# Shared score trees: the adds split between GpSimd and VectorE, with a new completion semaphore

A Trainium2 kernel in raw Bass, reviewed for correctness before it was run.

## The reference

~~~python
import numpy as np
import jax
import jax.numpy as jnp
def _softmax(x, axis=-1):
    return jax.nn.softmax(x, axis=axis)
def _gelu(x):
    return jax.nn.gelu(x, approximate=True)
def _silu(x):
    return jax.nn.silu(x)
def _sigmoid(x):
    return jax.nn.sigmoid(x)
def _layernorm(x, axis=-1, eps=1e-05):
    m = jnp.mean(x, axis=axis, keepdims=True)
    v = jnp.var(x, axis=axis, keepdims=True)
    return (x - m) / jnp.sqrt(v + eps)
def _scatter_add(tgt, idx, src, axis=0):
    return tgt.at[idx].add(src)
def _segment_sum(src, seg, n):
    return jax.ops.segment_sum(src, seg, n)
kernel_name = 'mk_vit_tower_d1_tok_img256_r4_9e0397'
def setup_inputs(seed: int=0):
    np.random.seed(seed)
    _w = jnp.asarray
    def _rec_inputs():
        import jax
        import jax.numpy as jnp
        _rk = jax.random.key(seed)
        x = -0.00040386 + 0.999972 * jax.random.normal(jax.random.fold_in(_rk, 1), (64, 128, 64, 3), jnp.float32)
        return x
    x = _rec_inputs()
    def _L0_tok_setup():
        import jax, jax.numpy as jnp
        import numpy as np
        B, T, J, LAT = (128, 128, 64, 64)
        EPS = 1e-05
        def layernorm(x, g, b):
            m = jnp.mean(x, axis=-1, keepdims=True)
            v = jnp.var(x, axis=-1, keepdims=True)
            return (x - m) * jax.lax.rsqrt(v + EPS) * g + b
        def conv2d(x, w, b, pad):
            y = jax.lax.conv_general_dilated(x, w, window_strides=(1, 1), padding=pad, dimension_numbers=('NCHW', 'OIHW', 'NCHW'))
            return y + b[None, :, None, None]
        key = jax.random.key(seed)
        ks = jax.random.split(key, 10)
        s = 0.02
        return {'x': jax.random.normal(ks[0], (B, T, J, 3), dtype=jnp.float32), 'ln0_g': jnp.ones((J * 3,), jnp.float32), 'ln0_b': jnp.zeros((J * 3,), jnp.float32), 'ln1_g': jnp.ones((J * 2,), jnp.float32), 'ln1_b': jnp.zeros((J * 2,), jnp.float32), 'conv1_w': jax.random.normal(ks[1], (T, T, 5, 3), jnp.float32) * s, 'conv1_b': jnp.zeros((T,), jnp.float32), 'conv2_w': jax.random.normal(ks[2], (T, T, 5, 2), jnp.float32) * s, 'conv2_b': jnp.zeros((T,), jnp.float32), 'conv3_w': jax.random.normal(ks[3], (2 * T, T, 5, 2), jnp.float32) * s, 'conv3_b': jnp.zeros((2 * T,), jnp.float32), 'out_w': jax.random.normal(ks[4], (2 * J, LAT), jnp.float32) * s, 'out_b': jnp.zeros((LAT,), jnp.float32)}
    _L0_tok_all = _L0_tok_setup()
    _L0_tok_in = {k: v for k, v in _L0_tok_all.items() if k in ('ln0_g', 'ln0_b', 'ln1_g', 'ln1_b', 'conv1_w', 'conv1_b', 'conv2_w', 'conv2_b', 'conv3_w', 'conv3_b', 'out_w', 'out_b')}
    del _L0_tok_all
    def _L0_attn_setup():
        import jax, jax.numpy as jnp
        import numpy as np
        D_MODEL = 64
        N_HEAD = 8
        def _l1_scores(q, k):
            scale = 1.0 / np.sqrt(q.shape[-1]).astype(np.float32)
            q_sbhw = q.transpose(1, 0, 2, 3)
            def one_query(qs):
                return -jnp.sum(jnp.abs(qs[:, None, :, :] - k), axis=-1) * scale
            s = jax.lax.map(one_query, q_sbhw)
            return s.transpose(1, 0, 2, 3)
        key = jax.random.key(seed)
        ks = jax.random.split(key, 3)
        b, t = (4, 250)
        x = jax.random.normal(ks[0], (b, t, D_MODEL), jnp.float32)
        wqv_w = 0.005 * jax.random.normal(ks[1], (3 * N_HEAD * D_MODEL, D_MODEL), jnp.float32)
        wqv_b = jnp.zeros((3 * N_HEAD * D_MODEL,), jnp.float32)
        wk = 0.005 * jnp.ones((N_HEAD, D_MODEL), jnp.float32)
        fanin_w = 0.005 * jax.random.normal(ks[2], (D_MODEL, D_MODEL), jnp.float32)
        fanin_b = jnp.zeros((D_MODEL,), jnp.float32)
        return dict(x=x, wqv_w=wqv_w, wqv_b=wqv_b, wk=wk, fanin_w=fanin_w, fanin_b=fanin_b)
    _L0_attn_all = _L0_attn_setup()
    _L0_attn_in = {k: v for k, v in _L0_attn_all.items() if k in ('wqv_w', 'wqv_b', 'wk', 'fanin_w', 'fanin_b')}
    del _L0_attn_all
    def _L0_ffn_setup():
        import jax, jax.numpy as jnp
        import numpy as np
        B, K, D = (128, 16, 64)
        E = 32
        H = int(D * 0.25)
        key = jax.random.key(seed)
        ks = jax.random.split(key, 7)
        d_rs = D ** (-0.5)
        h_rs = H ** (-0.5)
        x = jax.random.normal(ks[0], (B, K, D), dtype=jnp.float32)
        router_w = jax.random.uniform(ks[1], (E, D), jnp.float32, -d_rs, d_rs)
        router_b = jax.random.uniform(ks[2], (E,), jnp.float32, -d_rs, d_rs)
        W1 = jax.random.uniform(ks[3], (E, D, H), jnp.float32, -h_rs, h_rs)
        b1 = jax.random.uniform(ks[4], (E, H), jnp.float32, -h_rs, h_rs)
        W2 = jax.random.uniform(ks[5], (E, H, D), jnp.float32, -d_rs, d_rs)
        b2 = jax.random.uniform(ks[6], (E, D), jnp.float32, -d_rs, d_rs)
        return {'x': x, 'router_w': router_w, 'router_b': router_b, 'W1': W1, 'b1': b1, 'W2': W2, 'b2': b2}
    _L0_ffn_all = _L0_ffn_setup()
    _L0_ffn_in = {k: v for k, v in _L0_ffn_all.items() if k in ('router_w', 'router_b', 'W1', 'b1', 'W2', 'b2')}
    del _L0_ffn_all
    return {'x': x, 'L0_tok_ln0_g': _L0_tok_in['ln0_g'], 'L0_tok_ln0_b': _L0_tok_in['ln0_b'], 'L0_tok_ln1_g': _L0_tok_in['ln1_g'], 'L0_tok_ln1_b': _L0_tok_in['ln1_b'], 'L0_tok_conv1_w': _L0_tok_in['conv1_w'], 'L0_tok_conv1_b': _L0_tok_in['conv1_b'], 'L0_tok_conv2_w': _L0_tok_in['conv2_w'], 'L0_tok_conv2_b': _L0_tok_in['conv2_b'], 'L0_tok_conv3_w': _L0_tok_in['conv3_w'], 'L0_tok_conv3_b': _L0_tok_in['conv3_b'], 'L0_tok_out_w': _L0_tok_in['out_w'], 'L0_tok_out_b': _L0_tok_in['out_b'], 'L0_attn_wqv_w': _L0_attn_in['wqv_w'], 'L0_attn_wqv_b': _L0_attn_in['wqv_b'], 'L0_attn_wk': _L0_attn_in['wk'], 'L0_attn_fanin_w': _L0_attn_in['fanin_w'], 'L0_attn_fanin_b': _L0_attn_in['fanin_b'], 'L0_ffn_router_w': _L0_ffn_in['router_w'], 'L0_ffn_router_b': _L0_ffn_in['router_b'], 'L0_ffn_W1': _L0_ffn_in['W1'], 'L0_ffn_b1': _L0_ffn_in['b1'], 'L0_ffn_W2': _L0_ffn_in['W2'], 'L0_ffn_b2': _L0_ffn_in['b2']}
def reference(x, L0_tok_ln0_g, L0_tok_ln0_b, L0_tok_ln1_g, L0_tok_ln1_b, L0_tok_conv1_w, L0_tok_conv1_b, L0_tok_conv2_w, L0_tok_conv2_b, L0_tok_conv3_w, L0_tok_conv3_b, L0_tok_out_w, L0_tok_out_b, L0_attn_wqv_w, L0_attn_wqv_b, L0_attn_wk, L0_attn_fanin_w, L0_attn_fanin_b, L0_ffn_router_w, L0_ffn_router_b, L0_ffn_W1, L0_ffn_b1, L0_ffn_W2, L0_ffn_b2):
    import jax
    import jax.numpy as jnp
    def _L0_tok_ref(x, ln0_g, ln0_b, ln1_g, ln1_b, conv1_w, conv1_b, conv2_w, conv2_b, conv3_w, conv3_b, out_w, out_b):
        import jax, jax.numpy as jnp
        import numpy as np
        B, T, J, LAT = (128, 128, 64, 64)
        EPS = 1e-05
        def layernorm(x, g, b):
            m = jnp.mean(x, axis=-1, keepdims=True)
            v = jnp.var(x, axis=-1, keepdims=True)
            return (x - m) * jax.lax.rsqrt(v + EPS) * g + b
        def conv2d(x, w, b, pad):
            y = jax.lax.conv_general_dilated(x, w, window_strides=(1, 1), padding=pad, dimension_numbers=('NCHW', 'OIHW', 'NCHW'))
            return y + b[None, :, None, None]
        b, t, j, d = x.shape
        h = layernorm(x.reshape(b, t, j * 3), ln0_g, ln0_b).reshape(b, t, j, 3)
        h = jax.nn.relu(conv2d(h, conv1_w, conv1_b, ((2, 2), (1, 1))))
        h = layernorm(h.reshape(b, t, j * 3), ln0_g, ln0_b).reshape(b, t, j, 3)
        h = jax.nn.relu(conv2d(h, conv2_w, conv2_b, ((2, 2), (0, 0))))
        h = layernorm(h.reshape(b, t, j * 2), ln1_g, ln1_b).reshape(b, t, j, 2)
        h = jax.nn.relu(conv2d(h, conv3_w, conv3_b, ((2, 2), (0, 0))))
        h = h.reshape(b, 2 * t, j)
        res = jnp.concatenate([h[:, :t, :], h[:, t:, :]], axis=2)
        res = layernorm(res, ln1_g, ln1_b)
        return res @ out_w + out_b
    def _L0_attn_ref(x, wqv_w, wqv_b, wk, fanin_w, fanin_b):
        import jax, jax.numpy as jnp
        import numpy as np
        D_MODEL = 64
        N_HEAD = 8
        def _l1_scores(q, k):
            scale = 1.0 / np.sqrt(q.shape[-1]).astype(np.float32)
            q_sbhw = q.transpose(1, 0, 2, 3)
            def one_query(qs):
                return -jnp.sum(jnp.abs(qs[:, None, :, :] - k), axis=-1) * scale
            s = jax.lax.map(one_query, q_sbhw)
            return s.transpose(1, 0, 2, 3)
        b, t, d = x.shape
        h = N_HEAD
        v = (x @ wqv_w.T + wqv_b).reshape(b, t, 3 * h, d)
        q, vf, vb = (v[:, :, :h], v[:, :, h:2 * h], v[:, :, 2 * h:])
        k = x[:, :, None, :] * wk[None, None]
        a = _l1_scores(q, k)
        a = jnp.concatenate([a, jnp.zeros((b, 1, t, h), a.dtype)], axis=1)
        a = jax.nn.softmax(a, axis=1)[:, :t]
        bf = jnp.einsum('bsdh,bshw->bdhw', a, vf)
        bb = jnp.einsum('bdsh,bshw->bdhw', a, vb)
        o = (bf + bb).sum(axis=2).reshape(b, t, d)
        y = o * jax.nn.sigmoid(1.702 * o)
        y = y @ fanin_w.T + fanin_b
        return x + y
    def _L0_ffn_ref(x, router_w, router_b, W1, b1, W2, b2):
        import jax, jax.numpy as jnp
        import numpy as np
        B, K, D = (128, 16, 64)
        E = 32
        H = int(D * 0.25)
        xf = x.reshape(-1, D)
        logits = xf @ router_w.T + router_b
        idx = jnp.argmax(logits, axis=-1)
        w1t = jnp.take(W1, idx, axis=0)
        h = jnp.einsum('nd,ndh->nh', xf, w1t) + jnp.take(b1, idx, axis=0)
        h = jax.nn.relu(h)
        w2t = jnp.take(W2, idx, axis=0)
        out = jnp.einsum('nh,nhd->nd', h, w2t) + jnp.take(b2, idx, axis=0)
        out = jax.nn.relu(out)
        return out.reshape(x.shape)
    h = _L0_tok_ref(x, L0_tok_ln0_g, L0_tok_ln0_b, L0_tok_ln1_g, L0_tok_ln1_b, L0_tok_conv1_w, L0_tok_conv1_b, L0_tok_conv2_w, L0_tok_conv2_b, L0_tok_conv3_w, L0_tok_conv3_b, L0_tok_out_w, L0_tok_out_b)
    h = h + _L0_attn_ref(_layernorm(h, axis=-1), L0_attn_wqv_w, L0_attn_wqv_b, L0_attn_wk, L0_attn_fanin_w, L0_attn_fanin_b)
    h = h + _L0_ffn_ref(_layernorm(h, axis=-1), L0_ffn_router_w, L0_ffn_router_b, L0_ffn_W1, L0_ffn_b1, L0_ffn_W2, L0_ffn_b2)
    return h
_drawn_inputs = setup_inputs
def setup_inputs(seed=0):
    import zlib
    import numpy as np
    out = dict(_drawn_inputs(seed))
    spreads = {'L0_tok_ln0_g': (1.0, 0.2),
     'L0_tok_ln0_b': (0.0, 0.1),
     'L0_tok_ln1_g': (1.0, 0.2),
     'L0_tok_ln1_b': (0.0, 0.1),
     'L0_tok_conv1_b': (0.0, 0.1),
     'L0_tok_conv2_b': (0.0, 0.1),
     'L0_tok_conv3_b': (0.0, 0.1),
     'L0_tok_out_b': (0.0, 0.1),
     'L0_attn_wqv_b': (0.0, 0.685),
     'L0_attn_wk': (0.004999999888241291, 0.6),
     'L0_attn_fanin_b': (0.0, 0.1)}
    factors = {'L0_attn_wqv_w': 8.0, 'L0_attn_fanin_w': 5.469, 'L0_ffn_b1': 4.026}
    for name, (base, spread) in spreads.items():
        noise = np.random.default_rng([zlib.crc32(name.encode()), seed]).standard_normal(out[name].shape)
        drawn = base * np.exp(spread * noise) if base else spread * noise
        out[name] = jnp.asarray(drawn.astype(out[name].dtype))
    for name, factor in factors.items():
        out[name] = (out[name] * factor).astype(out[name].dtype)
    return out
~~~

## The kernel before

This version passed the check below.

Parts that the change does not touch are left out, as marked.

~~~python
from contextlib import ExitStack
import concourse.bass as bass
from concourse import mybir
F32 = mybir.dt.float32
BF16 = mybir.dt.bfloat16
ALU = mybir.AluOpType
ACT = mybir.ActivationFunctionType
AX = mybir.AxisListType
T = 128
J = 64
LAT = 64
HEADS = 8
HW = HEADS * LAT
E, HID = 32, 16
EPS = 1e-5
SB = 16
CHUNKS = T // SB
RING = 4
SLOTS = 2 * CHUNKS * HEADS
NOT_CHOSEN = -1e30
SHARED = [(2, 5), (3, 5), (2, 5), (1, 5), (2, 5), (1, 5), (2, 5), (0, 2, 4, 6),
          (), (1, 5), (2, 5), (1, 5), (2, 5), (1, 4, 5, 6), (2, 5), (0, 2, 4, 6)]
assert len(SHARED) == 2 * CHUNKS and all(len(x) % 2 == 0 and HEADS - 1 not in x for x in SHARED)
A_PAIR = sum(len(x) for x in SHARED)
TREES = A_PAIR // 2
D_PAIR = SLOTS - A_PAIR
PLACES = 3
GROUPS = 3
assert TREES % GROUPS == 0
LEVELS = 6
def shared(slot):
    return slot % HEADS in SHARED[slot // HEADS]
D_BEFORE = [sum(not shared(x) for x in range(s)) for s in range(SLOTS + 1)]
A_BEFORE = [sum(shared(x) for x in range(s)) for s in range(SLOTS + 1)]
class Steps:
    def __init__(self, names):
        self.names = names.split()
    def after(self, n, name):
        return n * len(self.names) + (self.names.index(name) + 1)
TOK_PE = Steps("conv1 conv2 conv3 turn out")
TOK_ACT = Steps("relu1 relu2 relu3a relu3b turned")
LN = "stat{0}0 stat{0}1 wait{0} aggr{0}0 aggr{0}1 eps{0} "
LN_APPLY = "gain{0}0 gain{0}1 shift{0}0 shift{0}1 "
TOK_DVE = Steps("".join(LN.format(x) + LN_APPLY.format(x) for x in "abc") + LN.format("d") + "norm0 norm1 h")
TOK_POOL = Steps("rstda rstdb rstdc rstdd")
NORM_DVE = Steps("stat0 stat1 wait aggr0 aggr1 eps x0 x1")
NORM_POOL = Steps("rstd hx")
NORM_PE = Steps("turn")
NORM_ACT = Steps("turned0 turned")
HAND_ACT = Steps("xT hx")
K_POOL = Steps("k rest1 part3")
K_ACT = Steps("part1 part2 kTa kTb")
K_PE = Steps("kTa kTb")
Q_PE = Steps("q")
Q_ACT = Steps("qpart1 qpart2")
Q_DVE = Steps("qrest1")
Q_POOL = Steps("qpart3")
AT_PE = Steps("vf vb turna turnb pv")
AT_ACT = Steps("vf vb exp0 exp1 exp2 exp3 exp4 exp5 exp6 exp7 scale0 scale1 scale2 scale3 scale4 scale5 scale6 scale7 turneda turnedb half tanh")
AT_DVE = Steps("den rden sum gate")
EX_PE = Steps("fan turn route turnoh hida hidb out back")
EX_DVE = Steps("h2 stat0 stat1 wait aggr0 aggr1 eps x0 x1 max eq rev max2 noh result")
EX_POOL = Steps("rstd")
EX_ACT = Steps("turned0 turned noh oh relua relub relu0 relu")
def spread(slot, at, length, count):
    return [n for n in range(count) if at + n * length // count == slot]
KQ_AT = dict(k=0, part1=11, rest1=12, part2=24, part3=25, kTa=44, kTb=46, q=10, qpart1=11, qrest1=14,
             qpart2=16, qpart3=16)
AT_AT = dict(vf=2, vb=3, exp=8, exp_len=9, den=19, scale=19, scale_len=7, turna=25, turnb=27, pv=30, pv_len=8,
             half=36, sum=37, tanh=43, gate=41)
SECOND = 66
EX_AT = dict(fan=43, h2=42, rstd=47, x=50, turn=52, route=55, pick=56, turnoh=58, hida=60, hidb=63, out=65, back=72)
NORM_AT = dict(stat=19, rstd=20, x=30, turn=42, hx=53)
HAND_AT = dict(xT=31, hx=46)
TOK_AT = dict(a=2, conv1=14, len1=15, b=35, conv2=46, len2=10, c=58, conv3=70, len3=22, d=91, turn=103,
              out=104, root=0, gap=9)
def vit_tower(nc, a, out):
    PAIRS = a["x"].shape[0] // 2
    x_v = a["x"].rearrange("b t f -> t b f")
    out_v = out.rearrange("b t w -> t b w")
    with ExitStack() as ctx:
        def sb(name, shape, dt=F32):
            return ctx.enter_context(nc.sbuf_tensor(name, shape, dt))
        def sem(name):
            return ctx.enter_context(nc.semaphore(name))
# ... lines 86 to 133 left out
        kparts = sb("kparts", [T, HEADS, 2, 3, 32], BF16)
        kT = sb("kT", [T, 2, HEADS, 2, T], BF16)
        qrest = sb("qrest", [T, HW])
        qparts = sb("qparts", [T, 2, 3, HW], BF16)
        flat = sb("flat", [T, RING, SB, HW], BF16)
        absd = sb("absd", [T, GROUPS, 2, 2, SB, 32])
        S = sb("S", [T, 2, HEADS, T])
        P = sb("P", [T, HEADS, 2, T])
        den = sb("den", [T, HEADS])
        den1 = sb("den1", [T, HEADS])
        rden = sb("rden", [T, HEADS])
        v = sb("v", [T, HEADS, 2, LAT])
        o_half = sb("o_half", [T, T])
        o = sb("o", [T, T])
# ... lines 148 to 160 left out
        result = sb("result", [T, 2, LAT])
        psU = ctx.enter_context(nc.psum_tensor("psU", [T, PLACES, 2, SB, 32], F32))
        psC = ctx.enter_context(nc.psum_tensor("psC", [T, 512], F32))
        psZ = ctx.enter_context(nc.psum_tensor("psZ", [T, 512], F32))
        psZb = psZ[:, :].bitcast(BF16)
        loaded_first = sem("loaded_first")
        loaded = sem("loaded")
        ready = sem("ready")
        filled = sem("filled")
        zeroed = sem("zeroed")
        x_in = sem("x_in")
        stored = sem("stored")
        flat_in = [sem(f"flat_in{n}") for n in range(RING)]
        d_made = sem("d_made")
        d_done = sem("d_done")
        a_made = sem("a_made")
        a_abs = sem("a_abs")
        a_tree = sem("a_tree")
        tok_pe, tok_act, tok_dve, tok_pool = (sem("tok_" + e) for e in ("pe", "act", "dve", "pool"))
        norm_pe, norm_act, norm_dve, norm_pool = (sem("norm_" + e) for e in ("pe", "act", "dve", "pool"))
        hand_act = sem("hand_act")
        keys_pe, keys_act, keys_pool = (sem("keys_" + e) for e in ("pe", "act", "pool"))
        queries_pe, queries_act, queries_dve, queries_pool = (sem("queries_" + e) for e in ("pe", "act", "dve", "pool"))
        at_pe, at_act, at_dve = (sem("at_" + e) for e in ("pe", "act", "dve"))
        ex_pe, ex_act, ex_dve, ex_pool = (sem("ex_" + e) for e in ("pe", "act", "dve", "pool"))
        first = [(ident, a["ident"]), (ln0g, a["ln0g"]), (ln0b, a["ln0b"]), (w1, a["w1"]), (b1, a["b1"])]
        weights = [
            (w2, a["w2"]), (b2, a["b2"]), (ln1g, a["ln1g"]), (ln1b, a["ln1b"]), (w3, a["w3"]), (b3, a["b3"]),
            (ln1g_col, a["ln1g_col"]), (ln1b_col, a["ln1b_col"]), (wout, a["wout"]), (bout, a["bout"]),
            (wk, a["wk"]), (rank, a["rank"]), (we2, a["we2"]),
        ]
        parts_of = [
            (wqv[0:65, :], a["wqv"]), (wfan[0:65, :], a["wfan"]), (wroute[0:65, :], a["wroute"]),
            (we1[0:65, :], a["we1"]), (we1[96:128, :], a["shut"]), (be2[0:E, :], a["be2"]),
        ]
        READY = 15
        FIRST = 16 * len(first)
        LOADED = 16 * (len(weights) + len(parts_of))
        block = ctx.enter_context(nc.Block())
        def program(eng, prologue, iteration, epilogue):
            prologue()
            iteration(0, late=False)
            with eng.Fori(1, PAIRS - 2) as i:
                iteration(i)
            iteration(PAIRS - 2, tokens=False)
            iteration(PAIRS - 1, tokens=False, ahead=False)
            epilogue()
        @block.sync
        def _(sp):
            sp.dma_start(xin[:, :, :], x_v[:, 0:2, :]).then_inc(x_in, 16)
            for dst, src in first:
                sp.dma_start(dst[:], src).then_inc(loaded_first, 16)
            for dst, src in weights:
                sp.dma_start(dst[:], src).then_inc(loaded, 16)
            sp.wait_ge(zeroed, 1)
            for dst, src in parts_of:
                sp.dma_start(dst, src).then_inc(loaded, 16)
            def load_x(p):
                sp.wait_ge(tok_dve, TOK_DVE.after(p - 1, "gaina1"))
                sp.dma_start(xin[:, :, :], x_v[:, bass.ds(2 * p, 2), :]).then_inc(x_in, 16)
            def load_flat(batch, b, c):
                for part in range(3):
                    sp.dma_start(flat[96 + part:97 + part, c % RING, :, :],
                                 qparts[SB * c:SB * c + SB, b, part, :]).then_inc(flat_in[c % RING], 16)
            def store(p):
                sp.wait_ge(ex_dve, EX_DVE.after(p, "result"))
                sp.dma_start(out_v[:, bass.ds(2 * p, 2), :], result[:, :, :]).then_inc(stored, 16)
            def prologue():
                load_x(1)
                sp.wait_ge(queries_pool, Q_POOL.after(0, "qpart3"))
                for c in range(RING):
                    load_flat(0, 0, c)
            def iteration(i, late=True, tokens=True, ahead=True):
                if tokens:
                    load_x(i + 2)
                for j in range(2 * CHUNKS):
                    c = j + RING
                    if c < 2 * CHUNKS or ahead:
                        sp.wait_ge(d_made, D_PAIR * i + D_BEFORE[HEADS * (j + 1)])
                        load_flat(2 * i + c // CHUNKS, c // CHUNKS % 2, c % CHUNKS)
                    if j == 10 and late:
                        store(i - 1)
            def epilogue():
                store(PAIRS - 1)
                sp.wait_ge(stored, 16 * PAIRS)
            program(sp, prologue, iteration, epilogue)
        @block.tensor
        def _(pe):
# ... lines 249 to 253 left out
            def unit(i, slot):
# ... lines 255 to 259 left out
                if hd == 0:
                    pe.wait_ge(flat_in[c % RING], 48 * (4 * i + (slot // HEADS) // RING + 1))
                if slot % 64 == 64 - RING * HEADS and not (isinstance(i, int) and 2 * i + b + 1 == 2 * PAIRS):
                    pe.wait_ge(queries_pool, Q_POOL.after(2 * i + b + 1, "qpart3"))
# ... lines 264 to 269 left out
                elif shared(before):
                    pe.wait_ge(a_abs, A_PAIR * j + A_BEFORE[before + 1])
                else:
                    pe.wait_ge(d_done, D_PAIR * j + D_BEFORE[before + 1])
# ... lines 274 to 347 left out
            def attend(p, b, slot):
# ... lines 349 to 356 left out
                for n, name in enumerate(("turna", "turnb")):
                    if slot == AT_AT[name]:
                        take_bank(at_act, AT_ACT.after(g, ("turneda", "turnedb")[n]))
                        pe.wait_ge(at_act, AT_ACT.after(g, ("scale3", "scale7")[n]))
                        for m in range(4):
                            mm = nc.tensor.transpose(psZ[:, m * T:m * T + T], P[:, 4 * n + m, 0, :], ident[:, :])
                        mm.then_inc(at_pe, 1)
                for n in spread(slot, AT_AT["pv"], AT_AT["pv_len"], HEADS):
                    if n == 0:
                        take_bank(at_dve, AT_DVE.after(g, "sum"))
                        pe.wait_ge(at_act, AT_ACT.after(g, "turnedb"))
                    mm = nc.tensor.matmul(psZ[:, 0:2 * T], v[:, n, :, :].rearrange("p a w -> p (a w)"),
                                          P[:, n, :, :].rearrange("p a t -> p (a t)"),
# ... lines 370 to 414 left out
            def prologue():
                pe.wait_ge(loaded_first, FIRST)
                pe.wait_ge(ready, READY)
                for s in range(SLOTS):
                    if s == TOK_AT["conv2"]:
                        pe.wait_ge(loaded, LOADED)
                    tok(0, s)
                for s in range(SLOTS):
                    norm(0, s)
                    kq(0, 0, s - SECOND)
                    tok(1, s)
            def iteration(i, late=True, tokens=True, ahead=True):
                if not isinstance(i, int) or i > 0:
                    if KQ_AT["kTb"] > AT_AT["pv"]:
                        bank[0] = (keys_act, K_ACT.after(2 * i, "kTb"))
                    else:
                        bank[0] = (at_dve, AT_DVE.after(2 * i - 2, "sum"))
                for s in range(SLOTS):
                    unit(i, s)
                    if late:
                        attend(i - 1, 1, s)
                    kq(i, 1, s)
                    if late:
                        experts(i - 1, s)
                    if ahead:
                        norm(i + 1, s)
                    attend(i, 0, s - SECOND)
                    if ahead:
                        kq(i + 1, 0, s - SECOND)
                    if tokens:
                        tok(i + 2, s)
            def epilogue():
                for s in range(SLOTS):
                    attend(PAIRS - 1, 1, s)
                    experts(PAIRS - 1, s)
            program(pe, prologue, iteration, epilogue)
        @block.scalar
        def _(act):
            def unit(i, slot):
                if not shared(slot):
                    return
                n = A_BEFORE[slot]
                act.wait_ge(a_made, A_PAIR * i + n + 1)
                if n % 2 == 0 and not (isinstance(i, int) and i == 0 and n < 2 * GROUPS):
                    act.wait_ge(a_tree, LEVELS * (TREES * i + n // 2 - (GROUPS - 1)))
                nc.scalar.activation(absd[:, n // 2 % GROUPS, n % 2], psU[:, slot % PLACES], ACT.Abs).then_inc(a_abs, 1)
            def tok(p, slot):
                if slot == TOK_AT["conv1"] + TOK_AT["len1"]:
                    act.wait_ge(tok_pe, TOK_PE.after(p, "conv1"))
                    nc.scalar.activation(y1[:, :, :], psC[:, 0:6 * J].rearrange("p (b f) -> p b f", b=2), ACT.Relu,
                                         bias=b1[:, 0:1]).then_inc(tok_act, 1)
                if slot == TOK_AT["conv2"] + TOK_AT["len2"]:
                    act.wait_ge(tok_pe, TOK_PE.after(p, "conv2"))
                    nc.scalar.activation(y2[:, :, :], psC[:, 0:4 * J].rearrange("p (b f) -> p b f", b=2), ACT.Relu,
                                         bias=b2[:, 0:1]).then_inc(tok_act, 1)
                if slot == TOK_AT["conv3"] + TOK_AT["len3"]:
                    act.wait_ge(tok_pe, TOK_PE.after(p, "conv3"))
                    for hf in range(2):
                        nc.scalar.activation(res[:, :, hf * J:hf * J + J],
                                             psC[:, hf * T:hf * T + T].rearrange("p (b j) -> p b j", b=2), ACT.Relu,
                                             bias=b3[:, hf:hf + 1]).then_inc(tok_act, 1)
                if slot == TOK_AT["turn"] + 1:
                    act.wait_ge(tok_pe, TOK_PE.after(p, "turn"))
# ... lines 478 to 480 left out
            def norm(p, slot):
                if slot == NORM_AT["turn"] + 1:
                    act.wait_ge(norm_pe, NORM_PE.after(p, "turn"))
                    if not (isinstance(p, int) and p == 0):
                        act.wait_ge(hand_act, HAND_ACT.after(p - 1, "xT"))
                    for b in range(2):
                        nc.scalar.activation(x1T[0:LAT, b * T:b * T + T], psZ[b * LAT:b * LAT + LAT, 0:T],
                                             ACT.Copy).then_inc(norm_act, 1)
            def hand(p, slot):
                if slot == HAND_AT["xT"]:
                    if not (isinstance(p, int) and p == 0):
                        act.wait_ge(at_pe, AT_PE.after(2 * p - 1, "vb"))
                    act.wait_ge(norm_act, NORM_ACT.after(p, "turned"))
                    nc.scalar.activation(x1T_late[0:LAT, :], x1T[0:LAT, :], ACT.Copy).then_inc(hand_act, 1)
                if slot == HAND_AT["hx"]:
                    if not (isinstance(p, int) and p == 0):
                        act.wait_ge(ex_dve, EX_DVE.after(p - 1, "h2"))
                    act.wait_ge(norm_pool, NORM_POOL.after(p, "hx"))
                    nc.scalar.activation(hx_late[:, :, :], hx[:, :, :], ACT.Copy).then_inc(hand_act, 1)
            def kq(p, b, slot):
# ... lines 501 to 507 left out
                for n, name in enumerate(("kTa", "kTb")):
                    if slot == KQ_AT[name] + 1:
                        act.wait_ge(keys_pe, K_PE.after(g, name))
                        if not (isinstance(p, int) and p == 0):
                            act.wait_ge(d_made, D_PAIR * (p - 1) + D_BEFORE[64 * (b + 1)])
                        nc.scalar.activation(kT[0:96, b, 4 * n:4 * n + 4, :, :].rearrange("p h a t -> p (h a t)"),
                                             psZb[0:96, 0:8 * T], ACT.Copy).then_inc(keys_act, 1)
                if slot == KQ_AT["qpart1"]:
                    act.wait_ge(queries_pe, Q_PE.after(g, "q"))
                    if not (isinstance(p, int) and p == 0):
                        act.wait_ge(flat_in[RING - 1], 48 * (4 * (p - 1) + 2 * b + 2))
                        act.wait_ge(flat_in[RING - 2], 48 * (4 * (p - 1) + 2 * b + 2))
                        act.wait_ge(flat_in[RING - 3], 48 * (4 * (p - 1) + 2 * b + 2))
                        act.wait_ge(flat_in[RING - 4], 48 * (4 * (p - 1) + 2 * b + 2))
                    nc.scalar.activation(qparts[:, b, 0, :], psZ[:, :], ACT.Copy).then_inc(queries_act, 1)
                if slot == KQ_AT["qpart2"]:
                    act.wait_ge(queries_dve, Q_DVE.after(g, "qrest1"))
                    nc.scalar.activation(qparts[:, b, 1, :], qrest[:, :], ACT.Copy).then_inc(queries_act, 1)
            def attend(p, b, slot):
                g = 2 * p + b
                for n, name in enumerate(("vf", "vb")):
                    if slot == AT_AT[name] + 1:
                        act.wait_ge(at_pe, AT_PE.after(g, name))
                        nc.scalar.activation(v[:, :, 1 - n, :], psZ[:, :].rearrange("p (h w) -> p h w", h=HEADS),
                                             ACT.Copy).then_inc(at_act, 1)
                for n in spread(slot, AT_AT["exp"], AT_AT["exp_len"], HEADS):
                    if n == 0:
                        act.wait_ge(d_done, D_PAIR * p + D_BEFORE[64 * (b + 1)])
                        act.wait_ge(a_tree, LEVELS * (TREES * p + A_BEFORE[64 * (b + 1)] // 2))
                    nc.scalar.activation(P[:, n, 0, :], S[:, b, n, :], ACT.Exp, scale=-1.0 / 8.0,
                                         accum_out=den[:, n:n + 1]).then_inc(at_act, 1)
                for n in spread(slot, AT_AT["scale"], AT_AT["scale_len"], HEADS):
                    if n == 0:
                        act.wait_ge(at_dve, AT_DVE.after(g, "rden"))
                    nc.scalar.activation(P[:, n, 0, :], P[:, n, 0, :], ACT.Copy, scale=rden[:, n:n + 1]).then_inc(at_act, 1)
                for n, name in enumerate(("turna", "turnb")):
                    if slot == AT_AT[name] + 1:
                        act.wait_ge(at_pe, AT_PE.after(g, name))
                        nc.scalar.activation(P[:, 4 * n:4 * n + 4, 1, :],
                                             psZ[:, :].rearrange("p (h t) -> p h t", h=4), ACT.Copy).then_inc(at_act, 1)
                if slot == AT_AT["half"]:
                    act.wait_ge(at_pe, AT_PE.after(g, "pv"))
                    if not (isinstance(g, int) and g == 0):
                        act.wait_ge(at_dve, AT_DVE.after(g - 1, "sum"))
                    nc.scalar.activation(o_half[0:LAT, :], psZ[LAT:2 * LAT, T:2 * T], ACT.Copy).then_inc(at_act, 1)
                if slot == AT_AT["tanh"]:
                    act.wait_ge(at_dve, AT_DVE.after(g, "sum"))
                    nc.scalar.activation(th[0:LAT, :], o[0:LAT, :], ACT.Tanh, scale=0.851).then_inc(at_act, 1)
            def experts(p, slot):
                if slot == EX_AT["turn"] + 1:
# ... lines 558 to 576 left out
            def prologue():
                act.wait_ge(loaded_first, FIRST)
                act.wait_ge(ready, READY)
                for s in range(SLOTS):
                    if s == TOK_AT["conv2"]:
                        act.wait_ge(loaded, LOADED)
                    tok(0, s)
                for s in range(SLOTS):
                    norm(0, s)
                    kq(0, 0, s - SECOND)
                    tok(1, s)
            def iteration(i, late=True, tokens=True, ahead=True):
                for s in range(SLOTS):
                    unit(i, s)
                    if late:
                        attend(i - 1, 1, s)
                    kq(i, 1, s)
                    if late:
                        experts(i - 1, s)
                    hand(i, s)
# ... lines 597 to 603 left out
            def epilogue():
                for s in range(SLOTS):
                    attend(PAIRS - 1, 1, s)
                    experts(PAIRS - 1, s)
            program(act, prologue, iteration, epilogue)
        @block.vector
        def _(dve):
            def unit(i, slot):
                if shared(slot):
                    return
                b, c, hd = slot // 64, slot // HEADS % CHUNKS, slot % HEADS
                n = D_BEFORE[slot]
                if slot % 64 == 0 and not (isinstance(i, int) and i == 0):
                    dve.wait_ge(at_act, AT_ACT.after(2 * i + b - 2, "exp7"))
                dve.wait_ge(d_made, D_PAIR * i + n + 1)
                nc.vector.tensor_reduce(S[:, b, hd, SB * c:SB * c + SB],
                                        psU[:, slot % PLACES].rearrange("p a s w -> p s a w"), AX.XY, ALU.add,
                                        apply_absolute_value=True).then_inc(d_done, 1)
            def stats(x, name, sm, after):
                for b in range(2):
                    nc.vector.bn_stats(st[name][:, b, :], x[:, b, :]).then_inc(sm, 1)
                dve.wait_ge(sm, after("stat1"))
                nc.vector.memset(spare[:, :], 0.0).then_inc(sm, 1)
                for b in range(2):
                    nc.vector.bn_aggr(mv[name][:, b, :], st[name][:, b, :]).then_inc(sm, 1)
                dve.wait_ge(sm, after("aggr1"))
                nc.vector.tensor_scalar_add(ve[name][:, :], mv[name][:, :, 1], EPS).then_inc(sm, 1)
            def affine(x, name, g, bb, dst, n, p):
                for b in range(2):
                    nc.vector.scalar_tensor_tensor(lt[:, b, 0:n], x[:, b, :], mv[name][:, b, 0:1], g[:, :],
                                                   ALU.subtract, ALU.mult).then_inc(tok_dve, 1)
                dve.wait_ge(tok_pool, TOK_POOL.after(p, "rstd" + name))
                for b in range(2):
                    dve.wait_ge(tok_dve, TOK_DVE.after(p, f"gain{name}{b}"))
                    nc.vector.scalar_tensor_tensor(dst[:, b, 2:2 + J, :].rearrange("p j w -> p (j w)"),
                                                   lt[:, b, 0:n], rstd[name][:, b:b + 1], bb[:, :],
                                                   ALU.mult, ALU.add).then_inc(tok_dve, 1)
            def tok(p, slot):
                def after(name):
                    return lambda s: TOK_DVE.after(p, s[:-1] + name + s[-1])
                if slot == TOK_AT["a"]:
                    dve.wait_ge(x_in, 16 * (p + 1))
                    if not (isinstance(p, int) and p == 0):
                        dve.wait_ge(tok_dve, TOK_DVE.after(p - 1, "h"))
                    stats(xin, "a", tok_dve, after("a"))
# ... lines 649 to 668 left out
                if slot == TOK_AT["out"] + 1:
# ... lines 670 to 672 left out
                    nc.vector.tensor_tensor(h[:, :, :], psC[:, 0:2 * LAT].rearrange("p (b w) -> p b w", b=2),
                                            bout[:, :, :], ALU.add).then_inc(tok_dve, 1)
            def norm(p, slot):
                if slot == NORM_AT["stat"]:
# ... lines 677 to 693 left out
            def attend(p, b, slot):
                g = 2 * p + b
                if slot == AT_AT["den"]:
                    dve.wait_ge(at_act, AT_ACT.after(g, "exp7"))
                    nc.vector.tensor_scalar_add(den1[:, :], den[:, :], 1.0).then_inc(at_dve, 1)
                    dve.wait_ge(at_dve, AT_DVE.after(g, "den"))
                    nc.vector.reciprocal(rden[:, :], den1[:, :]).then_inc(at_dve, 1)
                if slot == AT_AT["sum"]:
                    dve.wait_ge(at_act, AT_ACT.after(g, "half"))
                    if not (isinstance(g, int) and g == 0):
                        dve.wait_ge(at_dve, AT_DVE.after(g - 1, "gate"))
                    nc.vector.tensor_tensor(o[0:LAT, :], psZ[0:LAT, 0:T], o_half[0:LAT, :], ALU.add)\
                        .then_inc(at_dve, 1)
                if slot == AT_AT["gate"]:
                    dve.wait_ge(at_act, AT_ACT.after(g, "tanh"))
                    nc.vector.scalar_tensor_tensor(gT[0:LAT, b, :], th[0:LAT, :], 1.0, o[0:LAT, :],
                                                   ALU.add, ALU.mult).then_inc(at_dve, 1)
            def experts(p, slot):
                def done(name):
# ... lines 713 to 715 left out
                if slot == EX_AT["h2"]:
                    dve.wait_ge(ex_pe, EX_PE.after(p, "fan"))
                    dve.wait_ge(hand_act, HAND_ACT.after(p, "hx"))
                    nc.vector.scalar_tensor_tensor(h2[:, :, :], zl, 0.5, hx_late[:, :, :],
                                                   ALU.mult, ALU.add).then_inc(ex_dve, 1)
                    dve.wait_ge(ex_dve, done("h2"))
                    stats(h2, "e", ex_dve, done)
# ... lines 723 to 727 left out
                if slot == EX_AT["pick"]:
                    dve.wait_ge(ex_pe, EX_PE.after(p, "route"))
                    nc.vector.tensor_reduce(top[:, :], zr, AX.X, ALU.max).then_inc(ex_dve, 1)
                    dve.wait_ge(ex_dve, done("max"))
                    nc.vector.tensor_tensor(eq[:, :, :], zr, top[:, :].unsqueeze(2).broadcast_to([T, 2, E]),
# ... lines 733 to 735 left out
                    dve.wait_ge(ex_dve, done("rev"))
                    nc.vector.tensor_reduce(top2[:, :], rev[:, :, :], AX.X, ALU.max).then_inc(ex_dve, 1)
                    dve.wait_ge(ex_dve, done("max2"))
                    nc.vector.tensor_tensor(noh[:, :, :], rev[:, :, :], top2[:, :].unsqueeze(2).broadcast_to([T, 2, E]),
                                            ALU.is_lt).then_inc(ex_dve, 1)
                if slot == EX_AT["back"] + 1:
                    dve.wait_ge(ex_pe, EX_PE.after(p, "back"))
                    if not (isinstance(p, int) and p == 0):
                        dve.wait_ge(stored, 16 * p)
                    nc.vector.tensor_tensor(result[:, :, :], zl, h2[:, :, :], ALU.add).then_inc(ex_dve, 1)
            def prologue():
                for t in (c1in, c2in, c3in, xa, ohT):
# ... lines 748 to 761 left out
                def fill(part):
                    rows = slice(32 * part, 32 * part + 32)
                    nc.vector.tensor_copy(
                        flat[rows].rearrange("p r s (n w) -> p (r s n) w", w=32),
                        ident_b[rows, rows].unsqueeze(1).broadcast_to([32, RING * SB * HW // 32, 32])) \
                        .then_inc(filled, 1)
                dve.wait_ge(ready, READY)
                for s in range(SLOTS):
                    tok(0, s)
                    if s == TOK_AT["conv1"]:
                        fill(0)
                        dve.wait_ge(loaded, LOADED)
                    if s == TOK_AT["conv3"]:
                        fill(1)
                for s in range(SLOTS):
                    norm(0, s)
                    kq(0, 0, s - SECOND)
                    tok(1, s)
                    if s == TOK_AT["conv1"]:
                        fill(2)
            def iteration(i, late=True, tokens=True, ahead=True):
                for s in range(SLOTS):
                    unit(i, s)
                    if late:
                        attend(i - 1, 1, s)
                    kq(i, 1, s)
                    if late:
                        experts(i - 1, s)
                    if ahead:
                        norm(i + 1, s)
                    attend(i, 0, s - SECOND)
                    if ahead:
                        kq(i + 1, 0, s - SECOND)
                    if tokens:
                        tok(i + 2, s)
            def epilogue():
                for s in range(SLOTS):
                    attend(PAIRS - 1, 1, s)
                    experts(PAIRS - 1, s)
            program(dve, prologue, iteration, epilogue)
        @block.gpsimd
        def _(pool):
            def unit(i, slot):
                if not shared(slot) or A_BEFORE[slot] % 2 == 0:
                    return
                b, c, hd = slot // 64, slot // HEADS % CHUNKS, slot % HEADS
                n = A_BEFORE[slot]
                heads = SHARED[slot // HEADS]
                first = heads[heads.index(hd) - 1]
                buf = n // 2 % GROUPS
                base = LEVELS * (TREES * i + n // 2)
                pool.wait_ge(a_abs, A_PAIR * i + n + 1)
                t = absd[:, buf]
                lo, hi = (t[:, :, m].rearrange("p u s w -> p u (s w)") for m in range(2))
                nc.gpsimd.tensor_tensor(lo, lo, hi, ALU.add).then_inc(a_tree, 1)
                w = 32
                for level in range(1, LEVELS):
                    w //= 2
                    lo, hi = t[:, :, 0, :, 0:w], t[:, :, 0, :, w:2 * w]
                    dst = lo
                    if level == LEVELS - 1:
                        dst = S[:, b, first:hd + 1:hd - first, SB * c:SB * c + SB].unsqueeze(3)
                        if slot % 64 < 8 and not (isinstance(i, int) and i == 0):
                            pool.wait_ge(at_act, AT_ACT.after(2 * i + b - 2, "exp7"))
                    pool.wait_ge(a_tree, base + level)
                    nc.gpsimd.tensor_tensor(dst, lo, hi, ALU.add).then_inc(a_tree, 1)
            def root(name, dve_sem, value, pool_sem):
                pool.wait_ge(dve_sem, value)
                nc.gpsimd.tensor_tensor(rstd[name][:, :], ve[name][:, :], half[:, :], ALU.pow).then_inc(pool_sem, 1)
            def tok(p, slot):
                for name in "abcd":
                    if slot == TOK_AT[name] + TOK_AT["root"]:
                        root(name, tok_dve, TOK_DVE.after(p, "eps" + name), tok_pool)
            def norm(p, slot):
                if slot == NORM_AT["rstd"]:
                    root("n", norm_dve, NORM_DVE.after(p, "eps"), norm_pool)
                if slot == NORM_AT["hx"]:
                    pool.wait_ge(norm_dve, NORM_DVE.after(p, "x1"))
                    if not (isinstance(p, int) and p == 0):
                        pool.wait_ge(hand_act, HAND_ACT.after(p - 1, "hx"))
                    nc.gpsimd.tensor_tensor(hx[:, :, :], h[:, :, :], x1[:, :, :], ALU.add).then_inc(norm_pool, 1)
            def kq(p, b, slot):
                g = 2 * p + b
                if slot == KQ_AT["k"]:
                    pool.wait_ge(norm_dve, NORM_DVE.after(p, "x1"))
                    if not (isinstance(g, int) and g == 0):
                        pool.wait_ge(keys_pool, K_POOL.after(g - 1, "part3"))
                    nc.gpsimd.tensor_tensor(k[:, :, :, :].rearrange("p h a w -> p h (a w)"),
                                            x1[:, b, :].unsqueeze(1).broadcast_to([T, HEADS, LAT]),
                                            wk[:, :, :], ALU.mult).then_inc(keys_pool, 1)
                if slot == KQ_AT["rest1"]:
                    pool.wait_ge(keys_act, K_ACT.after(g, "part1"))
                    nc.gpsimd.tensor_tensor(k[:, :, :, :], k[:, :, :, :], kparts[:, :, :, 0, :],
                                            ALU.subtract).then_inc(keys_pool, 1)
                if slot == KQ_AT["part3"]:
                    pool.wait_ge(keys_act, K_ACT.after(g, "part2"))
                    nc.gpsimd.tensor_tensor(kparts[:, :, :, 2, :], k[:, :, :, :], kparts[:, :, :, 1, :],
                                            ALU.subtract).then_inc(keys_pool, 1)
                if slot == KQ_AT["qpart3"]:
                    pool.wait_ge(queries_act, Q_ACT.after(g, "qpart2"))
                    nc.gpsimd.tensor_tensor(qparts[:, b, 2, :], qrest[:, :], qparts[:, b, 1, :],
                                            ALU.subtract).then_inc(queries_pool, 1)
            def experts(p, slot):
                if slot == EX_AT["rstd"]:
                    root("e", ex_dve, EX_DVE.after(p, "eps"), ex_pool)
            def prologue():
                pool.wait_ge(ready, READY)
                for s in range(SLOTS):
                    if s == TOK_AT["conv2"]:
                        pool.wait_ge(loaded, LOADED)
                    tok(0, s)
                for s in range(SLOTS):
                    norm(0, s)
                    kq(0, 0, s - SECOND)
                    tok(1, s)
            def iteration(i, late=True, tokens=True, ahead=True):
                for s in range(SLOTS):
                    unit(i, s)
# ... lines 880 to 928 left out
def kernel(**inputs):
# ... lines 930 to 934 left out
    aps = {name: nc.dram_tensor("in_" + name, v.shape, mb.dt.from_np(v.dtype), kind="ExternalInput").ap()
           for name, v in arrays.items()}
    out = nc.dram_tensor("out_h", (arrays["x"].shape[0], T, LAT), F32, kind="ExternalOutput").ap()
# ... lines 938 to 941 left out
~~~

## The change

The change takes work off GpSimd in the L1-score units whose absolute values ScalarE makes. GpSimd now runs three tree levels in place in `absd`. VectorE finishes each pair of units with one `tensor_reduce` into `S`, issued `LAST_AFTER = 8` slots later so that it seldom waits. A new semaphore `a_done` counts finished pairs, and ScalarE uses it both to reuse `absd` and to start the exponentials.

~~~diff
--- before.py
+++ after.py
@@ -26,9 +26,10 @@
 D_PAIR = SLOTS - A_PAIR
 PLACES = 3
 GROUPS = 3
 assert TREES % GROUPS == 0
-LEVELS = 6
+LEVELS = 3
+LAST_AFTER = 8
 def shared(slot):
     return slot % HEADS in SHARED[slot // HEADS]
 D_BEFORE = [sum(not shared(x) for x in range(s)) for s in range(SLOTS + 1)]
 A_BEFORE = [sum(shared(x) for x in range(s)) for s in range(SLOTS + 1)]
@@ -175,8 +176,9 @@
         d_done = sem("d_done")
         a_made = sem("a_made")
         a_abs = sem("a_abs")
         a_tree = sem("a_tree")
+        a_done = sem("a_done")
         tok_pe, tok_act, tok_dve, tok_pool = (sem("tok_" + e) for e in ("pe", "act", "dve", "pool"))
         norm_pe, norm_act, norm_dve, norm_pool = (sem("norm_" + e) for e in ("pe", "act", "dve", "pool"))
         hand_act = sem("hand_act")
         keys_pe, keys_act, keys_pool = (sem("keys_" + e) for e in ("pe", "act", "pool"))
@@ -455,9 +457,9 @@
                     return
                 n = A_BEFORE[slot]
                 act.wait_ge(a_made, A_PAIR * i + n + 1)
                 if n % 2 == 0 and not (isinstance(i, int) and i == 0 and n < 2 * GROUPS):
-                    act.wait_ge(a_tree, LEVELS * (TREES * i + n // 2 - (GROUPS - 1)))
+                    act.wait_ge(a_done, TREES * i + n // 2 - (GROUPS - 1))
                 nc.scalar.activation(absd[:, n // 2 % GROUPS, n % 2], psU[:, slot % PLACES], ACT.Abs).then_inc(a_abs, 1)
             def tok(p, slot):
                 if slot == TOK_AT["conv1"] + TOK_AT["len1"]:
                     act.wait_ge(tok_pe, TOK_PE.after(p, "conv1"))
@@ -532,9 +534,9 @@
                                              ACT.Copy).then_inc(at_act, 1)
                 for n in spread(slot, AT_AT["exp"], AT_AT["exp_len"], HEADS):
                     if n == 0:
                         act.wait_ge(d_done, D_PAIR * p + D_BEFORE[64 * (b + 1)])
-                        act.wait_ge(a_tree, LEVELS * (TREES * p + A_BEFORE[64 * (b + 1)] // 2))
+                        act.wait_ge(a_done, TREES * p + A_BEFORE[64 * (b + 1)] // 2)
                     nc.scalar.activation(P[:, n, 0, :], S[:, b, n, :], ACT.Exp, scale=-1.0 / 8.0,
                                          accum_out=den[:, n:n + 1]).then_inc(at_act, 1)
                 for n in spread(slot, AT_AT["scale"], AT_AT["scale_len"], HEADS):
                     if n == 0:
@@ -618,8 +620,23 @@
                 dve.wait_ge(d_made, D_PAIR * i + n + 1)
                 nc.vector.tensor_reduce(S[:, b, hd, SB * c:SB * c + SB],
                                         psU[:, slot % PLACES].rearrange("p a s w -> p s a w"), AX.XY, ALU.add,
                                         apply_absolute_value=True).then_inc(d_done, 1)
+            def last_adds(i, slot):
+                if not shared(slot) or A_BEFORE[slot] % 2 == 0:
+                    return
+                b, c, hd = slot // 64, slot // HEADS % CHUNKS, slot % HEADS
+                n = A_BEFORE[slot]
+                heads = SHARED[slot // HEADS]
+                first = heads[heads.index(hd) - 1]
+                dve.wait_ge(a_tree, LEVELS * (TREES * i + n // 2 + 1))
+                nc.vector.tensor_reduce(S[:, b, first:hd + 1:hd - first, SB * c:SB * c + SB],
+                                        absd[:, n // 2 % GROUPS, :, 0, :, 0:4], AX.X, ALU.add).then_inc(a_done, 1)
+            def shared_units(i, slot, late):
+                if slot >= LAST_AFTER:
+                    last_adds(i, slot - LAST_AFTER)
+                elif late:
+                    last_adds(i - 1, slot + SLOTS - LAST_AFTER)
             def stats(x, name, sm, after):
                 for b in range(2):
                     nc.vector.bn_stats(st[name][:, b, :], x[:, b, :]).then_inc(sm, 1)
                 dve.wait_ge(sm, after("stat1"))
@@ -781,8 +798,9 @@
                         fill(2)
             def iteration(i, late=True, tokens=True, ahead=True):
                 for s in range(SLOTS):
                     unit(i, s)
+                    shared_units(i, s, late)
                     if late:
                         attend(i - 1, 1, s)
                     kq(i, 1, s)
                     if late:
@@ -795,20 +813,19 @@
                     if tokens:
                         tok(i + 2, s)
             def epilogue():
                 for s in range(SLOTS):
+                    if s < LAST_AFTER:
+                        last_adds(PAIRS - 1, s + SLOTS - LAST_AFTER)
                     attend(PAIRS - 1, 1, s)
                     experts(PAIRS - 1, s)
             program(dve, prologue, iteration, epilogue)
         @block.gpsimd
         def _(pool):
             def unit(i, slot):
                 if not shared(slot) or A_BEFORE[slot] % 2 == 0:
                     return
-                b, c, hd = slot // 64, slot // HEADS % CHUNKS, slot % HEADS
                 n = A_BEFORE[slot]
-                heads = SHARED[slot // HEADS]
-                first = heads[heads.index(hd) - 1]
                 buf = n // 2 % GROUPS
                 base = LEVELS * (TREES * i + n // 2)
                 pool.wait_ge(a_abs, A_PAIR * i + n + 1)
                 t = absd[:, buf]
@@ -817,15 +834,10 @@
                 w = 32
                 for level in range(1, LEVELS):
                     w //= 2
                     lo, hi = t[:, :, 0, :, 0:w], t[:, :, 0, :, w:2 * w]
-                    dst = lo
-                    if level == LEVELS - 1:
-                        dst = S[:, b, first:hd + 1:hd - first, SB * c:SB * c + SB].unsqueeze(3)
-                        if slot % 64 < 8 and not (isinstance(i, int) and i == 0):
-                            pool.wait_ge(at_act, AT_ACT.after(2 * i + b - 2, "exp7"))
                     pool.wait_ge(a_tree, base + level)
-                    nc.gpsimd.tensor_tensor(dst, lo, hi, ALU.add).then_inc(a_tree, 1)
+                    nc.gpsimd.tensor_tensor(lo, lo, hi, ALU.add).then_inc(a_tree, 1)
             def root(name, dve_sem, value, pool_sem):
                 pool.wait_ge(dve_sem, value)
                 nc.gpsimd.tensor_tensor(rstd[name][:, :], ve[name][:, :], half[:, :], ALU.pow).then_inc(pool_sem, 1)
             def tok(p, slot):
~~~

## The check

The check is the build for the chip, then a run in the instruction-level simulator with its race detector on. The run must end, and the outputs must be finite and agree with the reference within bounds. The ways it can end:

A. it passes
B. a data race: two accesses to the same memory (SBUF, PSUM or DRAM) that nothing orders, a PSUM bank conflict among them
C. a semaphore race: a wait that different increments can meet, or an increment or clear that is not ordered with a wait and can change what the wait sees
D. deadlock or hang: instructions wait on each other for ever, whether the build finds the cycle, the simulator stops, or the run times out
E. NaN or inf turns up in an output or on the way
F. wrong values: finite, but they differ from the reference by more than the check allows
G. a read of memory that was never written or still holds another tile's data, or an access out of bounds
H. the build refuses the kernel: no space, an operand or instruction that the hardware rules do not allow, or a check of the builder such as low-precision accumulation
I. the chip stops the program with an error

## The review, before the run

**Widths in the split tree (the main doubt).** `absd` is `[T, GROUPS, 2, 2, SB, 32]`, so each unit has 2 × 32 = 64 absolute differences per query.
- GpSimd's first add folds the two halves `m`, which leaves 32 columns at `m = 0`.
- The loop `for level in range(1, LEVELS)` with `LEVELS = 3` runs levels 1 and 2 only.
- Level 1 has `w = 16`: columns 0:16 += 16:32. Level 2 has `w = 8`: columns 0:8 += 8:16.
- Eight partial sums remain, in columns 0:8.
- VectorE reduces `absd[:, n // 2 % GROUPS, :, 0, :, 0:4]`, which is four of them. Columns 4:8 are never added.

A slice of 0:4 would need a further level with `w = 4`, that is `LEVELS = 4`. With three levels it would have to be 0:8. Each shared score therefore sums 32 of 64 dimensions.

**Does it show in the output?** `A_PAIR` is 36 of 128 slots. Head 5 is shared in 7 of the first batch's 8 chunks.
- q has rms of about 0.75 and k is small, so a distance is about 38 and its exponent about -4.8. Halved, it is about -2.4, and the weight before normalising grows about 11 times.
- For head 5 the denominator goes from about 2 to about 11, and the sum of the weights from about 0.5 to about 0.9.
- `o` moves by tens of percent. The attention branch, about 0.2 after fanin, moves by perhaps 0.1 against outputs of order 1. The argmax routing can flip as well.
- All values stay finite.

**`absd` reuse.** ScalarE writes tree X = 18i + n//2 into buffer X % 3 after `act.wait_ge(a_done, TREES * i + n // 2 - (GROUPS - 1))`. This means tree X-3 is finished. VectorE raises `a_done` after waiting for `a_tree` at `LEVELS * (TREES * i + n // 2 + 1)`, so GpSimd's accesses are ordered transitively. `TREES` = 18 is divisible by 3. Safe.

**GpSimd levels.** `pool.wait_ge(a_tree, base + level)` still separates dependent adds. The Trainium skill's "GPSIMD Engine Reference" asks for such a wait only where another core's partitions are read. All `a_tree` users scale with `LEVELS`.

**`S` overwrite.** The `exp7` wait removed from GpSimd is covered by VectorE's `unit`, which waits on `exp7` at slots 0 and 64. Neither slot is shared, so neither returns early. Every `last_adds` for that half comes later in VectorE's order. Slots 120..127 finish in the next iteration, still behind the slot-64 wait. Safe.

**`S` read.** The exponentials wait for `a_done` at 18p + 9 or 18p + 18. `A_BEFORE[64]` is 18 and `A_BEFORE[128]` is 36. The counts match one increment per tree.

**Progress.**
- The last trees of the halves end at slots 62 and 126, so they are reduced at slots 70 and 6. The exponentials start at 66 + 8 = 74 and at 8.
- The tightest buffer wait is tree 16, first slot 120, needing a reduce at 116; tree 17, first slot 124, needs 118. Tree 0 of the next pair (slot 130) needs 125.
- In `last_adds`, VectorE at slot s needs GpSimd only through s-8. No cycle.

**Loop ends.** Iteration 0 has `late=False`. The epilogue reduces the last eight slots before `attend`. Every pair gets 18 increments.

**Semaphores.** `a_done` starts at zero and only VectorE raises it, in order. Safe.

**Shapes and rules.** The input `[T, 2, 16, 4]` reduced over X gives `[T, 2, 16]`. `first:hd + 1:hd - first` selects exactly two heads, (1,4) and (5,6) included. Both operands are fp32 in SBUF, and every element read has been written.

Least trust: the `0:4` in `last_adds` against `LEVELS = 3`.

Chances: A 2%, B 3%, C 1%, D 1%, E 0.5%, F 91%, G 0.5%, H 0.8%, I 0.2%.
Forecast: F

## The result

The version gave wrong values.

~~~text
output 0 (64, 128, 64): relative error 1.984e-01 (under 2e-2 is asked for); farthest at (46, 117, 33): 1.895235538482666 for -0.14865745604038239
~~~

## The repair

A later version passed the same check. Against the failing version:

~~~diff
--- before.py
+++ after.py
@@ -624,19 +624,19 @@
             def last_adds(i, slot):
                 if not shared(slot) or A_BEFORE[slot] % 2 == 0:
                     return
                 b, c, hd = slot // 64, slot // HEADS % CHUNKS, slot % HEADS
                 n = A_BEFORE[slot]
                 heads = SHARED[slot // HEADS]
                 first = heads[heads.index(hd) - 1]
                 dve.wait_ge(a_tree, LEVELS * (TREES * i + n // 2 + 1))
                 nc.vector.tensor_reduce(S[:, b, first:hd + 1:hd - first, SB * c:SB * c + SB],
-                                        absd[:, n // 2 % GROUPS, :, 0, :, 0:4], AX.X, ALU.add).then_inc(a_done, 1)
+                                        absd[:, n // 2 % GROUPS, :, 0, :, 0:8], AX.X, ALU.add).then_inc(a_done, 1)
             def shared_units(i, slot, late):
                 if slot >= LAST_AFTER:
                     last_adds(i, slot - LAST_AFTER)
                 elif late:
                     last_adds(i - 1, slot + SLOTS - LAST_AFTER)
             def stats(x, name, sm, after):
                 for b in range(2):
                     nc.vector.bn_stats(st[name][:, b, :], x[:, b, :]).then_inc(sm, 1)
                 dve.wait_ge(sm, after("stat1"))
~~~

## Why

The fault is a width mismatch between the adds left on GpSimd and the reduce given to VectorE. `LEVELS = 3` decides how many columns still hold partial sums. `absd[:, n // 2 % GROUPS, :, 0, :, 0:4]` decides how many of them are added up. The two disagree.

Each unit puts 2 × 32 = 64 absolute differences per query into `absd`, one for each of the 64 dimensions of a head. GpSimd then makes three adds:

- The first adds the half `m = 1` to `m = 0`, leaving 32 columns.
- Level 1 has `w = 16` and adds columns 16:32 to 0:16.
- Level 2 has `w = 8` and adds columns 8:16 to 0:8.

`range(1, LEVELS)` stops there. Column j, for j from 0 to 7, now holds j, j+8, j+16 and j+24 of both halves, which is 8 dimensions. Eight columns are needed for all 64.

`last_adds` reduces only columns 0:4, so `S` receives 32 of the 64 dimensions. Columns 4:8 are complete, but after GpSimd's last write nothing reads them.

The version before had `LEVELS = 6`. It went on with `w = 4`, 2 and 1, and its last add wrote `S`, so nothing was lost.

The fault touches the shared units only, `A_PAIR` = 36 of 128 slots in each pair of batches. The other 92 slots still go through the VectorE `unit`, which reduces all 64 differences.

The exponential is taken with `scale=-1.0 / 8.0`. A sum over half the dimensions is too small, so its exponential is too large. `accum_out` puts the same excess into `den`. From there it runs through the attention output into the router and the experts.

Nothing else objects. The reduce over X gives `[T, 2, 16]` whether it reads four columns or eight, every element read has been written, and each tree still raises `a_done` once. The run ended and only the comparison caught the fault, with relative error 1.984e-01 against a limit of 2e-2. The farthest element is 1.895235538482666 for -0.14865745604038239, a gap of about 2.04.

The repair changes one slice, from `0:4` to `0:8`. This adds all eight partial sums, so `S` again covers 64 dimensions. It cures the fault; no bound or wait was loosened.

Everything else in the change is the same in the failing and the passing version: `LEVELS`, `LAST_AFTER`, the `a_done` waits, the dropped GpSimd `exp7` wait and the epilogue. The passing run therefore clears them under this check. Keeping `0:4` and setting `LEVELS = 4` should also give full sums, by the same count (not run).

The evidence does not settle how the 1.984e-01 divides between altered attention values and tokens sent to another expert. The large gap at (46, 117, 33) would fit a changed routing choice, but no intermediate value was printed.

## On a chip

Yes. The instructions name the wrong range, so a chip would likewise leave four of the eight partial sums out of each shared score and return wrong values; nothing in the short slice itself would raise an error. This rests on the code's own arithmetic; no chip run is shown.

## The review in hindsight

The review was right, in both cause and letter. The deciding step was to work out `w` for each level under the new `LEVELS`, reach "Eight partial sums remain, in columns 0:8", and compare that with the `0:4` in the reduce. Its proposed slice of `0:8` is the repair that passed.

It then asked whether the loss could hide under the tolerance. It found head 5 shared in 7 of the first batch's 8 chunks and estimated that the weights before normalising grow about 11 times. Its "perhaps 0.1" was a rough figure for the attention branch; the farthest element was off by about 2.04. The review had allowed for flipped routing, though no run shows that this was the reason.

The synchronisation it called safe (`a_done` counts, `absd` reuse, the `exp7` ordering) is unchanged in the version that passed.

## What to carry to other kernels

When a reduction tree is split between two engines, write down the live width after each level and check that the second engine's slice covers exactly the columns that the first one's loop leaves live. A reduce hides the length of its input axis: four columns and eight give the same output shape, so a shape, race or uninitialised-read check need not notice missing terms. When a level constant changes, look for literal widths elsewhere that depend on it; here a slice computed from `LEVELS` would have kept the two in step.
